# A change to a kernel

A Trainium2 kernel in raw Bass. Each change is traced through the code before it is run; then its result is given, and at the end why.

## The kernel

This version passes the check below. Parts that the changes do not touch are left out, as marked.

~~~python
import concourse.bass as bass
from concourse import mybir
from contextlib import ExitStack
NODES, D, EDGES = 6250, 64, 200000
P = 128
CHUNKS = 8
SLAB = CHUNKS * P
RING = 4
SLABS = -(-EDGES // (SLAB * RING)) * RING
TURNS = SLABS // RING
COLS = SLABS * CHUNKS
NP = 6400
DUMP = NP - P
ALIGN = 32
WINDOWS = DUMP // ALIGN + 1
BLK, SUB = 1280, 320
BLOCKS = NP // BLK
PUB = BLK // 2
TILES = PUB // P
PASSES = ("degree", "plain", "plain", "plain", "mlp", "plain")
HI = -(-NODES // P)
KEYS = 512
DTILES = NP // P
BATCH = 4
GROUPS = -(-NP * HI // (KEYS * BATCH)) * BATCH
SETS = -(-GROUPS // P)
QUAD = 4
KCOLS = COLS + QUAD
FAR = 4096.0
HALF, QUART = HI * P // 2, HI * P // 16
EPS_LN, EPS_H = 1e-5, 1e-7
class Steps:
    def __init__(self):
        self.base = 0
    def stage(self, turns, *names):
        base, n = self.base, len(names)
        self.base += turns * n
        return lambda turn, name: turn * n + (base + (names.index(name) + 1 if name else 0))
def gnn_kernel(nc, xT, src, dst, weight, eaT, consts, counts, small, mats, gamma_h, out):
    BF16, F16 = mybir.dt.bfloat16, mybir.dt.float16
    F32, I32 = mybir.dt.float32, mybir.dt.int32
    ALU = mybir.AluOpType
    ACT = mybir.ActivationFunctionType
    AX = mybir.AxisListType.X
    RMAX = bass.bass_isa.ReduceOp.max
    ds = bass.ds
    ctx = ExitStack()
    with ctx:
        def sb(name, shape, dt=F32):
            return ctx.enter_context(nc.sbuf_tensor(name, shape, dt))
        def sem(name):
            return ctx.enter_context(nc.semaphore(name))
        X = sb("X", [D, NP])
        ACC_full = sb("ACC", [P, NP])
        ACC = ACC_full[0:D, :]
        T12 = sb("T12", [P, 2 * NP])
        T1, T2 = T12[0:D, 0:NP], T12[0:D, NP:2 * NP]
        QW = T12[:, 0:WINDOWS * D]
        NORM_full = sb("NORM", [P, NP])
        NORM = NORM_full[0:D, :]
        DINV = sb("DINV", [D, NP])
# ... lines 62 to 68 left out
        WORK = sb("WORK", [P, 8192])
# ... lines 70 to 74 left out
        S = [WORK[0:D, i * BLK:(i + 1) * BLK] for i in range(6)]
# ... lines 76 to 82 left out
        nmx = WORK[:, 5000:5000 + SLABS]
        bi = WORK[:, 5200:5200 + SLABS].bitcast(I32)
        bf = WORK[:, 5400:5400 + SLABS]
        top = WORK[:, 5600:5601]
        topx = WORK[:, 5601:5602]
        topi = WORK[:, 5602:5603].bitcast(I32)
        lists = T12[:, 0:5 * KCOLS].rearrange("p (k c) -> p k c", k=5)
        key, low, wa, wb, wc = (T12[:, i * KCOLS:i * KCOLS + COLS] for i in range(5))
        gbase = T12[:, 7860:7860 + GROUPS]
        iota_h = T12[:, 8480:8480 + KEYS // 2].bitcast(F16)
        hot = T12[:, 8740:8740 + QUAD * KEYS // 2].bitcast(BF16).rearrange("p (s n) -> p s n", s=QUAD)
        planes = T12[:, 9764:9764 + QUAD * 4 * P // 2].bitcast(BF16).rearrange("p (s k n) -> p s k n", s=QUAD, k=4)
        q_key = T12[:, 11600:11600 + QUAD]
        q_low = T12[:, 11604:11604 + 3 * QUAD].rearrange("p (k c) -> p k c", k=3)
        q_wc = T12[:, 11616:11616 + QUAD]
        counts_out = ACC_full[:, 0:BATCH * KEYS].bitcast(BF16).rearrange("p (s n) -> p s n", s=2)
        dense_out = WORK[:, 0:2 * BATCH * KEYS].rearrange("p (s b n) -> p s b n", s=2, b=BATCH)
        ranges_sb = WORK[0:1, 4200:4200 + SETS * P * 4].bitcast(I32)
        kmax, kmin, mA, mB = (ACC_full[:, i * COLS:(i + 1) * COLS] for i in range(4))
        tri, one_sq, colno, farno = (T12[:, 11000:11128], T12[:, 11128:11256], NORM_full[:, 0:COLS], NORM_full[:, COLS:2 * COLS])
        rg = T12[:, 11300:11300 + 8 * 2 * SETS]
        g_lo, g_hi, g_n, g_off, g_first, g_last, g_tot, g_set = (rg[:, i * SETS:(i + 1) * SETS] for i in range(8))
        g_int = T12[:, 11500:11500 + SETS].bitcast(I32)
        rg_i = T12[:, 11400:11400 + 4 * SETS].bitcast(I32).rearrange("p (q k) -> p q k", k=4)
        src_f = NORM_full[:, 2 * COLS:3 * COLS]
        src_t = NORM_full[:, 3 * COLS:4 * COLS].bitcast(I32)
        iota_f = WORK[:, 5700:5700 + KEYS]
        part = WORK[:, 0:COLS // 2].bitcast(BF16)
        aw_sb = T12[:, 0:4 * (HALF // 2)].rearrange("p (s n) -> p s n", s=4)
        lt = WORK[:, 5000:5000 + 2 * D].rearrange("p (s f) -> p s f", s=2)
        cst = sb("cst", [P, 2 * P + 5 * D])
        ident, iota = cst[:, 0:P], cst[:, P:2 * P]
# ... lines 115 to 123 left out
        LA = WORK[0:D, 6 * BLK:6 * BLK + D]
        LT = WORK[0:D, 6 * BLK + D:6 * BLK + 2 * D]
        banks = ctx.enter_context(nc.psum_tensor("banks", [P, 8, 512], F32))
        A4 = banks[0:D, 0:4, 0:SUB]
        B4 = banks[0:D, 4:8, 0:SUB]
        table = nc.dram_tensor("table", [NP, D], F32).ap()
        ranges_dram = nc.dram_tensor("ranges", [SETS * P, 4], I32).ap()
        dense_w = nc.dram_tensor("dense_w", [GROUPS * KEYS, P], F32).ap()
        dense_c = nc.dram_tensor("dense_c", [P, GROUPS * KEYS], BF16).ap()
        qtable = nc.dram_tensor("qtable", [NP, D], F32).ap()
# ... lines 134 to 147 left out
        ea_loaded = [sem(f"ea_loaded{u}") for u in range(2)]
        turned_ready = sem("turned_ready")
        ohT_ready = sem("ohT_ready")
        z_ready = sem("z_ready")
        zsum_ready = sem("zsum_ready")
        h_ready = sem("h_ready")
        range_step = sem("range_step")
        ranges_stored, ranges_loaded = sem("ranges_stored"), sem("ranges_loaded")
        quad_taken = sem("quad_taken")
        wc_begun, wc_taken = sem("wc_begun"), sem("wc_taken")
        low_ready = [sem(f"low_ready{v}") for v in range(QUAD)]
        third_ready = [sem(f"third_ready{v}") for v in range(QUAD)]
        pair_ready = [sem(f"pair_ready{v}") for v in range(QUAD)]
        pair_free = [sem(f"pair_free{v}") for v in range(QUAD)]
        group_copied = sem("group_copied")
        batch_stored = sem("batch_stored")
        batches_free = sem("batches_free")
        tile_loaded = [sem(f"tile_loaded{u}") for u in range(4)]
        rows_taken = sem("rows_taken")
        tile_used = sem("tile_used")
        sweep_done = sem("sweep_done")
# ... lines 169 to 172 left out
        published = sem("published")
        q_loaded = sem("q_loaded")
        steps = Steps()
        at_setup = Steps().stage(1, "float", "pad", "negated", "slab_max", "all_max", "base_int", "base",
                                 "base_row", "base_float", "rel", "top", "all_top", "top_int", "round_count", "padded")
        at_range = Steps().stage(1, "low_i", "low", "hi_i", "hi", "key", "far", "neg", "part_a", "wa", "rest_a", "part_b", "wc",
                                 "wb", "kmax", "kmin", "positive", "last", "farno", "gbase", "iota",
                                 *[f"{n}{q}" for q in range(SETS) for n in ("below", "meets", "number", "hi", "distance", "lo")],
                                 "lo_pos", "lo_min", "one", "hi_one", "n", "n_up", "n_int", "n_quads", "quads", "before", "total", "tot", "set0",
                                 *[f"set{q}" for q in range(1, SETS)], "off_a", "first", "end", "four", "delta",
                                 "int0", "int1", "int2")
        at_deg = steps.stage(BLOCKS, "deg1", "deg0", "root0", "root1", "norm", "dinv")
        at_cheb = [steps.stage(1, "scaled", "done") for _ in range(3)]
        LN = ("mean", "centred", "squared", "var", "std", "inverse", "out")
        at_ln0 = steps.stage(BLOCKS, "product", "sum", *LN)
        at_c = steps.stage(1, "c1", "c1b", "c2", "c2b")
        at_P = steps.stage(2 * BLOCKS, "product")
        at_Q = steps.stage(2 * BLOCKS, "product")
        at_ln1 = steps.stage(BLOCKS, "product", "relu", "sum", *LN)
        at_m = []
        for _ in range(2):
# ... lines 194 to 209 left out
        def barrier(eng, n):
            eng.drain().then_inc(stage_done, 1)
            eng.wait_ge(stage_done, 5 * n)
        def begin(eng, at, i):
            if at(i, None):
                eng.wait_ge(node_step, at(i, None))
        def blk(t, i):
            return t[:, ds(i * BLK, BLK)]
        def sub(t, i, j):
            return t[:, ds(i * BLK + j * SUB, SUB)]
        def four(t):
            return t.rearrange("p (j n) -> p j n", j=4)
        def blk4(t, i):
            return four(blk(t, i))
        def quads_of(eng, g, n):
            bounds = ((0, GROUPS * COLS), (1, GROUPS * COLS), (-QUAD * GROUPS * COLS, COLS))
            return [eng.value_load(ranges_sb[0:1, ds(g * 4 + k, 1)], min_val=bounds[k][0], max_val=bounds[k][1]) for k in range(n)]
        def column_of(eng, q, delta):
            return nc.s_assert_within(eng.snap(q * QUAD + delta), 0, COLS - 1, skip_runtime_bounds_check_because="the ranges were made so")
        def slab_no(p, R, r, i, u):
            return (r + R * p) * SLABS + i * RING + u
        block = ctx.enter_context(nc.Block())
        @block.sync
        def _(sp):
            for to, of in ((dst_i, dst), (src_sb[:], src), (w_in, weight), (cst[:], consts), (X[:], xT),
                           (sm[:], small), (mat[:], mats), (gam[:], gamma_h), (colno, counts[:, 0:COLS]),
                           (tri, counts[:, COLS:COLS + P]), (one_sq, counts[:, COLS + P:COLS + 2 * P]),
                           (g_first, counts[:, COLS + 2 * P:COLS + 2 * P + SETS]), (iota_f, counts[:, COLS + 2 * P + SETS:])):
                sp.dma_start(to, of).then_inc(loaded, 16)
            count = [0, 0]
            def end():
                count[0] += 1
                barrier(sp, count[0])
            def publish(k, where):
                sp.wait_ge(rows_ready, 2 * BLOCKS * (k + 1))
                if where is None:
                    pass
                elif where is out:
                    full = NODES // P
                    sp.dma_start(out[0:full * P, :].rearrange("(t p) f -> p t f", p=P), rows[:, 0:full, :]).then_inc(published, 16)
                    sp.dma_start(out[full * P:NODES, :], rows[0:NODES - full * P, full, :]).then_inc(published, 16)
                    count[1] += 32
                else:
                    sp.dma_start(where.rearrange("(t p) f -> p t f", p=P), rows).then_inc(published, 16)
                    count[1] += 16
                if where is not None:
                    sp.wait_ge(published, count[1])
                end()
            sp.wait_ge(range_step, at_range(0, "int2"))
            sp.dma_start(ranges_dram.rearrange("(q p) k -> p q k", p=P), rg_i).then_inc(ranges_stored, 16)
            sp.wait_ge(ranges_stored, 16)
            sp.dma_start(ranges_sb, ranges_dram.rearrange("(a g) k -> a (g k)", a=1)).then_inc(ranges_loaded, 16)
            sp.wait_ge(ranges_loaded, 16)
            end()
            with sp.Fori(0, GROUPS // (2 * BATCH)) as i:
                for u in range(2):
                    sp.wait_ge(group_copied, i * (2 * BATCH) + (u + 1) * BATCH + 2)
                    sp.dma_start(dense_w[ds(i * (2 * BATCH * KEYS) + u * BATCH * KEYS, BATCH * KEYS), :]
                                 .rearrange("(b m j) l -> m b (j l)", b=BATCH, m=P), dense_out[:, u, :, :]).then_inc(batch_stored, 16)
                    sp.dma_start(dense_c[:, ds((i * 2 + u) * (BATCH * KEYS), BATCH * KEYS)], counts_out[:, u, :]).then_inc(batch_stored, 16)
                    sp.wait_ge(batch_stored, i * 64 + (u + 1) * 32)
                    sp.sem_inc(batches_free, 1)
            end()
            R = sp.value_load(rounds_i[0:1, 0:1], min_val=1, max_val=P)
# ... lines 274 to 284 left out
            windows = bass.AP(tensor=row.tensor, offset=row.offset, ap=[[D, P], [ALIGN * D, WINDOWS], [1, D]])
            sp.dma_start(QW.rearrange("p (j f) -> p j f", f=D), windows).then_inc(q_loaded, 16)
            sp.wait_ge(q_loaded, 16)
            end()
            with sp.Fori(0, R) as r:
                with sp.Fori(0, TURNS) as i:
                    for u in range(RING):
                        sp.wait_ge(slabs_free, slab_no(4, R, r, i, u) + 1 + (RING - 2))
                        sp.dma_start(ea_sb[:, u % 2, :], eaT[ds(i * RING + u, 1), :, :].rearrange("a f e -> f (a e)"))\
                          .then_inc(ea_loaded[u % 2], 16)
            end()
            end()
            for l in range(2):
                publish(5 + l, None)
                for sw in range(2):
                    with sp.Fori(0, DTILES // 2) as i:
                        for u in range(4):
                            sp.wait_ge(tile_used, i * 4 + ((2 * l + sw) * 2 * DTILES + u + 1))
                            sp.dma_start(aw_sb[:, u, :], dense_w[0:NP * HI, :].rearrange("(d h) l -> d (h l)", h=HI)[
                                ds(i * (2 * P) + u // 2 * P, P), sw * HALF + u % 2 * (HALF // 2):sw * HALF + (u % 2 + 1) * (HALF // 2)])\
# ... lines 305 to 316 left out
        def _(pool):
            count = [0]
            def end():
                count[0] += 1
                barrier(pool, count[0])
            pool.wait_ge(edges_step, at_setup(0, "slab_max"))
            nc.gpsimd.partition_all_reduce(nmx, nm, P, RMAX).then_inc(edges_step, 1)
            pool.wait_ge(edges_step, at_setup(0, "top"))
            nc.gpsimd.partition_all_reduce(topx, top, P, RMAX).then_inc(edges_step, 1)
            pool.wait_ge(range_step, at_range(0, "wb"))
            nc.gpsimd.partition_all_reduce(kmax, key, P, RMAX).then_inc(range_step, 1)
            nc.gpsimd.partition_all_reduce(kmin, neg, P, RMAX).then_inc(range_step, 1)
            pool.sem_inc(slabs_free, RING)
            pool.sem_inc(transposed, 2)
            for v in range(QUAD):
                pool.sem_inc(pair_free[v], 1)
            pool.sem_inc(pair_ready[QUAD - 1], 1)
            pool.sem_inc(third_ready[QUAD - 1], 1)
            pool.sem_inc(group_copied, 2)
            pool.sem_inc(batches_free, 2)
            pool.sem_inc(tile_used, 4)
            end()
            end()
            R = pool.value_load(rounds_i[0:1, 0:1], min_val=1, max_val=P)
            def gathers(p):
                with pool.Fori(0, R) as r:
                    with pool.Fori(0, TURNS) as i:
                        for u in range(RING):
                            pool.wait_ge(slabs_free, slab_no(p, R, r, i, u) + 1)
                            nc.gpsimd.tensor_copy(idx[:, u, :], src_sb[:, ds((i * RING + u) * CHUNKS, CHUNKS)]).then_inc(idx_ready, 1)
                            pool.wait_ge(idx_ready, slab_no(p - 1, R, r, i, u) + 1)
                            pool.sem_inc(slabs_begun, 1)
                            for c in range(CHUNKS):
                                nc.gpsimd.indirect_dma_start(
                                    out=g_sb[:, u, c * D:(c + 1) * D], out_offset=None, in_=table,
                                    in_offset=bass.IndirectOffsetOnAxis(ap=idx[:, u, c:c + 1], axis=0)).then_inc(gathered[u], 16)
# ... lines 353 to 381 left out
        def _(dve):
            V = nc.vector
            count = [0]
            def end():
                count[0] += 1
                barrier(dve, count[0])
            def did(ins):
                ins.then_inc(node_step, 1)
# ... lines 390 to 421 left out
            def ranges():
                at = lambda name: dve.wait_ge(range_step, at_range(0, name))
                fin = lambda ins: ins.then_inc(range_step, 1)
                fin(V.tensor_scalar(src_t, src_sb[:], P - 1, None, ALU.bitwise_and))
# ... lines 426 to 481 left out
                at("n")
                fin(V.tensor_scalar(g_n, g_n, float(QUAD - 1), None, ALU.add))
                at("n_up")
                fin(V.tensor_copy(g_int, g_n))
                at("n_int")
                fin(V.tensor_scalar(g_int, g_int, QUAD.bit_length() - 1, None, ALU.arith_shift_right))
                at("n_quads")
                fin(V.tensor_copy(g_n, g_int))
                at("total")
                fin(V.tensor_copy(g_tot, banks[:, 1, 0:SETS]))
                fin(V.memset(g_set, 0.0))
                for q in range(1, SETS):
                    at(f"set{q - 1}")
                    fin(V.tensor_tensor(g_set[:, q:q + 1], g_set[:, q - 1:q], g_tot[:, q - 1:q], ALU.add))
                at(f"set{SETS - 1}")
                fin(V.tensor_copy(g_off, banks[:, 0, 0:SETS]))
                at("off_a")
                fin(V.tensor_tensor(g_off, g_off, g_set, ALU.add))
                at("first")
                fin(V.tensor_tensor(g_tot, g_off, g_n, ALU.add))
                fin(V.tensor_scalar(g_hi, g_off, -float(QUAD), None, ALU.mult))
                at("four")
                fin(V.tensor_tensor(g_lo, g_lo, g_hi, ALU.add))
                at("delta")
                for k, v in enumerate((g_off, g_tot, g_lo)):
                    fin(V.tensor_copy(rg_i[:, :, k], v))
            def build_dense():
                with dve.Fori(0, GROUPS) as g:
                    first, past, delta = quads_of(dve, g, 3)
                    with dve.Fori(first, past) as q:
                        now = dve.snap(q + 1, min_val=1, max_val=GROUPS * COLS)
                        col = column_of(dve, q, delta)
                        dve.wait_ge(pair_ready[QUAD - 1], now)
                        V.tensor_copy(q_low, lists[:, 1:4, ds(col, QUAD)])
                        V.tensor_scalar(q_key, lists[:, 0, ds(col, QUAD)], gbase[:, ds(g, 1)], None, ALU.subtract).then_inc(quad_taken, 1)
                        dve.wait_ge(quad_taken, now)
                        for v in range(QUAD):
                            dve.wait_ge(pair_free[v], now)
                            V.tensor_scalar(planes[:, v, 0, :], iota_h[:, 0:P], q_low[:, 0, v:v + 1], None, ALU.is_equal).then_inc(low_ready[v], 1)
                            V.tensor_scalar(hot[:, v, :], iota_h, q_key[:, v:v + 1], None, ALU.is_equal)
                            dve.wait_ge(low_ready[v], now)
                            V.tensor_scalar(planes[:, v, 1, :], planes[:, v, 0, :], q_low[:, 1, v:v + 1], None, ALU.mult)
                            V.tensor_scalar(planes[:, v, 2, :], planes[:, v, 0, :], q_low[:, 2, v:v + 1], None, ALU.mult).then_inc(pair_ready[v], 1)
                end()
            def dense_pass(l):
                V.memset(ACC[:, 2 * HALF:NP], 0.0)
                for sw in range(2):
                    dve.wait_ge(tile_used, 4 + (2 * l + sw + 1) * 2 * DTILES)
                    V.tensor_copy(ACC[:, sw * HALF:(sw + 1) * HALF].rearrange("p (j n) -> p j n", j=8), banks[0:D, :, 0:QUART]).then_inc(sweep_copied, 1)
                end()
            def edge_pass(p, R):
                kind = PASSES[p]
# ... lines 534 to 536 left out
                dve.wait_ge(acc_cleared, p + 1)
                def one_hots(first, slot):
                    for c in range(CHUNKS):
                        last = V.tensor_scalar(oh[:, slot, c, :], iota, roff[:], rel[:, ds(first + c, 1)], ALU.add, ALU.is_equal)
                    last.then_inc(oh_ready, 1)
                with dve.Fori(0, R) as r:
                    dve.wait_ge(round_set, (R + 1) * (2 * p) + r * 2 + 2)
                    one_hots(0, 0)
                    with dve.Fori(0, TURNS) as i:
                        for u in range(RING):
# ... lines 547 to 554 left out
                            dve.wait_ge(slabs_free, n + RING)
                            V.tensor_tensor(ACC[:, ds(pos, P)], ACC[:, ds(pos, P)], banks[0:D, u % 2, 0:P], ALU.add).then_inc(slabs_free, 1)
                    dve.wait_ge(oh_ready, (r + R * p + 1) * (SLABS + 1))
                    V.tensor_scalar(roff[:], roff[:], float(P), None, ALU.add).then_inc(round_set, 1)
                    V.tensor_scalar(pos_i[:], pos_i[:], float(P), float(DUMP), ALU.add, ALU.min).then_inc(round_set, 1)
                end()
            def publish(k, make):
                for i in range(BLOCKS):
                    for u in range(2):
                        dve.wait_ge(transposed, i * 2 + (2 * BLOCKS * k + u + 1))
                        make(i, u, stage[:, u, :], ds(i * BLK + u * PUB, PUB)).then_inc(staged, 1)
                end()
            def scaled(a, b):
                return lambda i, u, to, cols: V.tensor_tensor(to, a[:, cols], b[:, cols], ALU.mult)
            def plain(a):
                return lambda i, u, to, cols: V.tensor_copy(to, a[:, cols])
            def product(at, bias):
                def make(i, u, to, cols):
                    dve.wait_ge(node_step, at(i * 2 + u, "product"))
                    of = banks[0:D, 2 * u:2 * u + 2, 0:SUB]
                    to = to.rearrange("p (j n) -> p j n", j=2)
                    return V.tensor_copy(to, of) if bias is None else V.tensor_scalar(to, of, bias, None, ALU.add)
                return make
            def layer_norm(at, first):
                for i in range(BLOCKS):
                    w = lambda name: dve.wait_ge(node_step, at(i, name))
                    first(i, w)
                    w("mean")
                    did(V.tensor_tensor(blk4(ACC, i), blk4(ACC, i), A4, ALU.subtract))
                    w("std")
                    did(V.reciprocal(S[1], S[1]))
                    w("inverse")
                    did(V.tensor_tensor(blk(X, i), blk(ACC, i), S[1], ALU.mult))
                end()
# ... lines 589 to 592 left out
            R = dve.value_load(rounds_i[0:1, 0:1], min_val=1, max_val=P)
# ... lines 594 to 611 left out
            def first0(i, w):
                w("product")
                did(V.scalar_tensor_tensor(blk4(ACC, i), A4, b0, blk4(X, i), ALU.add, ALU.add))
# ... lines 615 to 624 left out
            def first1(i, w):
                w("relu")
                did(V.tensor_tensor(blk(ACC, i), S[2], blk(X, i), ALU.add))
# ... lines 628 to 771 left out
        def _(act):
            C = nc.scalar
            count = [0]
            def end():
                count[0] += 1
                barrier(act, count[0])
            def did(ins):
                ins.then_inc(node_step, 1)
            def publish(k):
                for i in range(BLOCKS):
                    for u in range(2):
                        act.wait_ge(transposed, i * 2 + (2 * BLOCKS * k + u + 1 + 2))
                        C.activation(rows[:, ds(i * 2 * TILES + u * TILES, TILES), :],
                                     banks[:, 6 + u, 0:TILES * D].rearrange("p (t f) -> p t f", f=D), ACT.Copy).then_inc(rows_ready, 1)
                end()
            def layer_norm(at, first=None):
                for i in range(BLOCKS):
                    w = lambda name: act.wait_ge(node_step, at(i, name))
                    if first:
                        first(i, w)
                    w("centred")
                    did(C.activation(S[0], blk(ACC, i), ACT.Square))
                    w("var")
                    did(C.activation(four(S[1]), B4, ACT.Sqrt, bias=eps_c))
                end()
            end()
            def thirds(g):
                first, past, delta = quads_of(act, g, 3)
                with act.Fori(first, past) as q:
                    now = act.snap(q + 1, min_val=1, max_val=GROUPS * COLS)
                    col = column_of(act, q, delta)
                    act.wait_ge(third_ready[QUAD - 1], now)
                    act.sem_inc(wc_begun, 1)
                    C.activation(q_wc, lists[:, 4, ds(col, QUAD)], ACT.Copy).then_inc(wc_taken, 1)
                    act.wait_ge(wc_taken, now)
                    for v in range(QUAD):
                        act.wait_ge(low_ready[v], now)
                        C.activation(planes[:, v, 3, :], planes[:, v, 0, :], ACT.Copy, scale=q_wc[:, v:v + 1]).then_inc(third_ready[v], 1)
            def groups(i, ends):
                for u in range(2 * BATCH):
                    g = i * (2 * BATCH) + u
                    if not (ends and u == 2 * BATCH - 1):
                        thirds(g + 1)
                    b = u % BATCH
                    _, ended = quads_of(act, g, 2)
                    if b == 0:
                        act.wait_ge(batches_free, i * 2 + (u // BATCH + 1))
                    act.wait_ge(pair_free[QUAD - 1], ended + 1)
                    C.activation(dense_out[:, u // BATCH, b, :], banks[:, u % 2, :], ACT.Copy)
                    C.activation(counts_out[:, u // BATCH, b * KEYS:(b + 1) * KEYS], banks[:, 2 + u % 2, :], ACT.Copy).then_inc(group_copied, 1)
            thirds(0)
            with act.Fori(0, GROUPS // (2 * BATCH) - 1) as i:
                groups(i, False)
            groups(GROUPS // (2 * BATCH) - 1, True)
            end()
            R = act.value_load(rounds_i[0:1, 0:1], min_val=1, max_val=P)
            end()
            for i in range(BLOCKS):
                act.wait_ge(node_step, at_deg(i, "deg0"))
                did(C.activation(S[0], S[0], ACT.Sqrt))
                did(C.activation(S[1], S[1], ACT.Sqrt))
            end()
            for k in range(3):
# ... lines 835 to 842 left out
            with act.Fori(0, R) as r:
                with act.Fori(0, TURNS) as i:
                    for u in range(RING):
                        n = r * SLABS + i * RING + u
                        act.wait_ge(turned_ready, n + 1)
                        C.activation(ohT[:, 0:512], banks[:, 4, :], ACT.Copy)
                        C.activation(ohT[:, 512:1024], banks[:, 5, :], ACT.Copy).then_inc(ohT_ready, 1)
                        act.wait_ge(zsum_ready, n + 1)
                        C.activation(h_sb[:, u % 2, :], h_sb[:, u % 2, :], ACT.Relu).then_inc(h_ready, 1)
            end()
            def first1(i, w):
                w("product")
                did(C.activation(four(S[2]), A4, ACT.Relu, bias=c2))
            layer_norm(at_ln1, first1)
            for l in range(2):
                publish(5 + l)
                for sw in range(2):
                    with act.Fori(0, DTILES // 2) as i:
                        for v in range(2):
                            act.wait_ge(tile_used, i * 4 + ((2 * l + sw) * 2 * DTILES + 2 * v + 2))
                            C.activation(lt[:, v, :], rows[:, ds(i * 2 + v, 1), :], ACT.Copy).then_inc(rows_taken, 1)
                end()
                a1, a2, a3, a4, a5 = at_m[l]
# ... lines 866 to 922 left out
        def _(pe):
            T = nc.tensor
            count = [0]
            def end():
                count[0] += 1
                barrier(pe, count[0])
            def did(ins):
                ins.then_inc(node_step, 1)
            def edge_pass(p, R):
                kind = PASSES[p]
                with pe.Fori(0, R) as r:
                    with pe.Fori(0, TURNS) as i:
                        for u in range(RING):
# ... lines 936 to 938 left out
                            if kind == "mlp":
                                for c in range(CHUNKS):
                                    last = T.transpose(banks[:, 4 + c // 4, c % 4 * P:(c % 4 + 1) * P], oh[:, u % 2, c, :], ident)
                                last.then_inc(turned_ready, 1)
                                pos = pe.value_load(pos_i[0:1, ds(i * RING + u, 1)], min_val=0, max_val=DUMP)
                                pe.wait_ge(ohT_ready, m + 1)
                                pe.wait_ge(ea_loaded[u % 2], (r * (SLABS // 2) + i * (RING // 2) + (u // 2 + 1)) * 16)
                                for c in range(CHUNKS):
                                    z = banks[:, 2 + u % 2, c * D:(c + 1) * D]
                                    T.matmul(z, ohT[:, c * P:(c + 1) * P], QW[:, ds(pos * (D // ALIGN), D)], start=True, stop=False)
                                    last = T.matmul(z, ea_sb[:, u % 2, c * P:(c + 1) * P], W1c, start=False, stop=True)
                                last.then_inc(z_ready, 1)
                                pe.wait_ge(h_ready, m + 1)
                            elif kind == "plain":
                                pe.wait_ge(gathered[u], (((p - 1) * R + r) * TURNS + i + 1) * (16 * CHUNKS))
                            pe.wait_ge(slabs_free, n + 1 + (RING - 2))
                            for c in range(CHUNKS):
                                of = (ones128[:] if kind == "degree" else
                                      (g_sb[:, u, c * D:(c + 1) * D] if kind == "plain" else h_sb[:, u % 2, c * D:(c + 1) * D]))
                                last = T.matmul(banks[0:D, u % 2, 0:P], of, oh[:, u % 2, c, :], start=c == 0, stop=c == CHUNKS - 1)
                            last.then_inc(windows_ready, 1)
                end()
            def build_dense():
                def quad(q, u, begins):
                    now = pe.snap(q + 1, min_val=1, max_val=GROUPS * COLS)
                    for v in range(QUAD):
                        last_v = v == QUAD - 1
                        keys = hot[:, v, :].rearrange("p (m j) -> p j m", j=KEYS // P)
                        pe.wait_ge(pair_ready[v], now + 1 if last_v else now)
                        T.matmul(banks[:, 2 + u, :], planes[:, v, 0, :], hot[:, v, :], start=begins and v == 0, stop=False, skip_group_check=True)
                        pe.wait_ge(third_ready[v], now + 1 if last_v else now)
                        for j in range(KEYS // P):
                            for k in range(3):
                                last = T.matmul(banks[:, u, j * P:(j + 1) * P], keys[:, j, :], planes[:, v, 1 + k, :],
                                                start=begins and v == 0 and j == 0 and k == 0, stop=False, skip_group_check=True)
                        last.then_inc(pair_free[v], 1)
                with pe.Fori(0, GROUPS // 2) as i:
                    for u in range(2):
                        first, past = quads_of(pe, i * 2 + u, 2)
                        pe.wait_ge(group_copied, i * 2 + (u + 1))
                        quad(first, u, True)
                        with pe.If(past > first + 1):
                            with pe.Fori(first + 1, past) as q:
                                quad(q, u, False)
                end()
            def dense_pass(l):
                def tiles(sw, i, first):
                    for u in range(4):
                        if u % 2 == 0:
                            pe.wait_ge(rows_taken, i * 2 + ((2 * l + sw) * DTILES + u // 2 + 1))
                        pe.wait_ge(tile_loaded[u], i * 16 + ((2 * l + sw) * (DTILES // 2) + 1) * 16)
                        for j in range(4):
                            last = T.matmul(banks[0:D, u % 2 * 4 + j, 0:QUART], lt[:, u // 2, :], aw_sb[:, u, j * QUART:(j + 1) * QUART],
                                            start=first and u < 2, stop=False, skip_group_check=True)
                        last.then_inc(tile_used, 1)
                for sw in range(2):
                    if l or sw:
                        pe.wait_ge(sweep_copied, 2 * l + sw)
                    tiles(sw, 0, True)
                    with pe.Fori(1, DTILES // 2) as i:
                        tiles(sw, i, False)
                end()
            def publish(k, before=None):
                for i in range(BLOCKS):
                    for u in range(2):
# ... lines 1004 to 1009 left out
                        for t in range(TILES):
                            last = T.transpose(banks[:, 6 + u, t * D:(t + 1) * D], stage[:, u, t * P:(t + 1) * P], ident[0:D, 0:D])
                        last.then_inc(transposed, 1)
                end()
            def product(at, W):
                def before(i, u):
                    for j in range(2):
                        last = T.matmul(banks[0:D, 2 * u + j, 0:SUB], W, X[:, ds(i * BLK + u * PUB + j * SUB, SUB)], start=True, stop=True)
                    did(last)
                return before
            def times(to, W, of, start=True, stop=True):
                for j in range(4):
                    last = T.matmul(to[:, j, :], W, of(j), start=start, stop=stop)
                return last
            def many(to, i, pairs):
                for j in range(4):
                    for k, (W, a) in enumerate(pairs):
                        last = T.matmul(to[:, j, :], W, sub(a, i, j), start=k == 0, stop=k == len(pairs) - 1)
                return last
            def s_of(k):
                return lambda j: S[k][:, j * SUB:(j + 1) * SUB]
            def layer_norm(at, pairs=None):
                for i in range(BLOCKS):
                    w = lambda name: pe.wait_ge(node_step, at(i, name))
                    if pairs:
                        begin(pe, at, i)
                        did(many(A4, i, pairs))
                    w("sum")
                    did(times(A4, MEAN, lambda j: sub(ACC, i, j)))
                    w("squared")
                    did(times(B4, MEAN, s_of(0)))
                end()
            pe.wait_ge(range_step, at_range(0, "quads"))
            T.matmul(banks[:, 0, 0:SETS], tri, g_n, start=True, stop=True).then_inc(range_step, 1)
            T.matmul(banks[:, 1, 0:SETS], one_sq, g_n, start=True, stop=True).then_inc(range_step, 1)
            end()
            build_dense()
            R = pe.value_load(rounds_i[0:1, 0:1], min_val=1, max_val=P)
# ... lines 1048 to 1103 left out
def kernel(**inputs):
# ... lines 1105 to 1109 left out
    def columns(v, fill):
        padded = np.full(SLABS * SLAB, fill, v.dtype)
        padded[:EDGES] = v
        return np.ascontiguousarray(padded.reshape(COLS, P).T)
# ... lines 1114 to 1148 left out
    aps = {k: nc.dram_tensor("in_" + k, v.shape, mybir.dt.from_np(v.dtype), kind="ExternalInput").ap() for k, v in arrays.items()}
    out = nc.dram_tensor("out", (NODES, D), mybir.dt.float32, kind="ExternalOutput").ap()
# ... lines 1151 to 1154 left out
~~~

## The check

Each version is built for the chip and then run in the instruction-level simulator with its race detector on. The run must end, and the outputs must be finite and agree with the reference within bounds. A version can fail by a data race, a semaphore race, a deadlock, NaN or inf, wrong values, a read of memory that it has not written, or a refusal by the build. The simulator fills memory that was never written with NaN and refuses most reads of bytes that still belong to an earlier tile.

## Change 1, to the kernel above

~~~diff
--- before.py
+++ after.py
@@ -25,6 +25,8 @@
 GROUPS = -(-NP * HI // (KEYS * BATCH)) * BATCH
 SETS = -(-GROUPS // P)
 QUAD = 4
+QRING = 4
+SPAN = 8
 KCOLS = COLS + QUAD
 FAR = 4096.0
 HALF, QUART = HI * P // 2, HI * P // 16
@@ -92,9 +94,7 @@
         iota_h = T12[:, 8480:8480 + KEYS // 2].bitcast(F16)
         hot = T12[:, 8740:8740 + QUAD * KEYS // 2].bitcast(BF16).rearrange("p (s n) -> p s n", s=QUAD)
         planes = T12[:, 9764:9764 + QUAD * 4 * P // 2].bitcast(BF16).rearrange("p (s k n) -> p s k n", s=QUAD, k=4)
-        q_key = T12[:, 11600:11600 + QUAD]
-        q_low = T12[:, 11604:11604 + 3 * QUAD].rearrange("p (k c) -> p k c", k=3)
-        q_wc = T12[:, 11616:11616 + QUAD]
+        quads = T12[:, 11600:11600 + QRING * 5 * QUAD].rearrange("p (s k c) -> p s k c", s=QRING, k=5)
         counts_out = ACC_full[:, 0:BATCH * KEYS].bitcast(BF16).rearrange("p (s n) -> p s n", s=2)
         dense_out = WORK[:, 0:2 * BATCH * KEYS].rearrange("p (s b n) -> p s b n", s=2, b=BATCH)
         ranges_sb = WORK[0:1, 4200:4200 + SETS * P * 4].bitcast(I32)
@@ -102,6 +102,7 @@
         tri, one_sq, colno, farno = (T12[:, 11000:11128], T12[:, 11128:11256], NORM_full[:, 0:COLS], NORM_full[:, COLS:2 * COLS])
         rg = T12[:, 11300:11300 + 8 * 2 * SETS]
         g_lo, g_hi, g_n, g_off, g_first, g_last, g_tot, g_set = (rg[:, i * SETS:(i + 1) * SETS] for i in range(8))
+        g_all, g_allint = T12[:, 11510:11511], T12[:, 11511:11512].bitcast(I32)
         g_int = T12[:, 11500:11500 + SETS].bitcast(I32)
         rg_i = T12[:, 11400:11400 + 4 * SETS].bitcast(I32).rearrange("p (q k) -> p q k", k=4)
         src_f = NORM_full[:, 2 * COLS:3 * COLS]
@@ -154,9 +155,9 @@
         range_step = sem("range_step")
         ranges_stored, ranges_loaded = sem("ranges_stored"), sem("ranges_loaded")
         quad_taken = sem("quad_taken")
-        wc_begun, wc_taken = sem("wc_begun"), sem("wc_taken")
+        quads_begun = sem("quads_begun")
+        quad_used = sem("quad_used")
         low_ready = [sem(f"low_ready{v}") for v in range(QUAD)]
-        third_ready = [sem(f"third_ready{v}") for v in range(QUAD)]
         pair_ready = [sem(f"pair_ready{v}") for v in range(QUAD)]
         pair_free = [sem(f"pair_free{v}") for v in range(QUAD)]
         group_copied = sem("group_copied")
@@ -179,8 +180,8 @@
                                  "wb", "kmax", "kmin", "positive", "last", "farno", "gbase", "iota",
                                  *[f"{n}{q}" for q in range(SETS) for n in ("below", "meets", "number", "hi", "distance", "lo")],
                                  "lo_pos", "lo_min", "one", "hi_one", "n", "n_up", "n_int", "n_quads", "quads", "before", "total", "tot", "set0",
-                                 *[f"set{q}" for q in range(1, SETS)], "off_a", "first", "end", "four", "delta",
-                                 "int0", "int1", "int2")
+                                 *[f"set{q}" for q in range(1, SETS)], "all", "off_a", "first", "end", "four", "delta", "turns",
+                                 "int0", "int1", "int2", "turns_up", "turns_int", "turns_set")
         at_deg = steps.stage(BLOCKS, "deg1", "deg0", "root0", "root1", "norm", "dinv")
         at_cheb = [steps.stage(1, "scaled", "done") for _ in range(3)]
         LN = ("mean", "centred", "squared", "var", "std", "inverse", "out")
@@ -255,7 +256,7 @@
                 if where is not None:
                     sp.wait_ge(published, count[1])
                 end()
-            sp.wait_ge(range_step, at_range(0, "int2"))
+            sp.wait_ge(range_step, at_range(0, "turns_set"))
             sp.dma_start(ranges_dram.rearrange("(q p) k -> p q k", p=P), rg_i).then_inc(ranges_stored, 16)
             sp.wait_ge(ranges_stored, 16)
             sp.dma_start(ranges_sb, ranges_dram.rearrange("(a g) k -> a (g k)", a=1)).then_inc(ranges_loaded, 16)
@@ -330,12 +331,25 @@
             pool.sem_inc(transposed, 2)
             for v in range(QUAD):
                 pool.sem_inc(pair_free[v], 1)
-            pool.sem_inc(pair_ready[QUAD - 1], 1)
-            pool.sem_inc(third_ready[QUAD - 1], 1)
+            pool.sem_inc(quad_used, QRING)
             pool.sem_inc(group_copied, 2)
             pool.sem_inc(batches_free, 2)
             pool.sem_inc(tile_used, 4)
             end()
+            def take(q, g, col):
+                slot = q & (QRING - 1)
+                pool.wait_ge(quad_used, q + 1)
+                pool.sem_inc(quads_begun, 1)
+                nc.gpsimd.tensor_copy(quads[:, ds(slot, 1), 1:5, :].rearrange("p s k c -> p (s k) c"), lists[:, 1:5, ds(col, QUAD)])
+                nc.gpsimd.tensor_tensor(quads[:, ds(slot, 1), 0, :].rearrange("p s c -> p (s c)"), lists[:, 0, ds(col, QUAD)],
+                                        gbase[:, ds(g, 1)].to_broadcast([P, QUAD]), ALU.subtract).then_inc(quad_taken, 1)
+            with pool.Fori(0, GROUPS) as g:
+                first, past, delta = quads_of(pool, g, 3)
+                with pool.Fori(first, past) as q:
+                    take(q, g, column_of(pool, q, delta))
+            _, past = quads_of(pool, GROUPS - 1, 2)
+            for k in range(QRING - 1):
+                take(pool.snap(past + k, min_val=0, max_val=GROUPS * COLS), 0, 0)
             end()
             R = pool.value_load(rounds_i[0:1, 0:1], min_val=1, max_val=P)
             def gathers(p):
@@ -494,6 +508,7 @@
                     at(f"set{q - 1}")
                     fin(V.tensor_tensor(g_set[:, q:q + 1], g_set[:, q - 1:q], g_tot[:, q - 1:q], ALU.add))
                 at(f"set{SETS - 1}")
+                fin(V.tensor_tensor(g_all, g_set[:, SETS - 1:SETS], g_tot[:, SETS - 1:SETS], ALU.add))
                 fin(V.tensor_copy(g_off, banks[:, 0, 0:SETS]))
                 at("off_a")
                 fin(V.tensor_tensor(g_off, g_off, g_set, ALU.add))
@@ -503,25 +518,32 @@
                 at("four")
                 fin(V.tensor_tensor(g_lo, g_lo, g_hi, ALU.add))
                 at("delta")
+                fin(V.tensor_scalar(g_all, g_all, float(QRING - 1 - (SETS * P - GROUPS)), None, ALU.add))
                 for k, v in enumerate((g_off, g_tot, g_lo)):
                     fin(V.tensor_copy(rg_i[:, :, k], v))
+                at("turns")
+                fin(V.tensor_copy(g_allint, g_all))
+                at("turns_up")
+                fin(V.tensor_scalar(g_allint, g_allint, QRING.bit_length() - 1, None, ALU.arith_shift_right))
+                at("turns_int")
+                fin(V.tensor_copy(rg_i[0:1, 0, 3:4], g_allint[0:1, :]))
             def build_dense():
-                with dve.Fori(0, GROUPS) as g:
-                    first, past, delta = quads_of(dve, g, 3)
-                    with dve.Fori(first, past) as q:
-                        now = dve.snap(q + 1, min_val=1, max_val=GROUPS * COLS)
-                        col = column_of(dve, q, delta)
-                        dve.wait_ge(pair_ready[QUAD - 1], now)
-                        V.tensor_copy(q_low, lists[:, 1:4, ds(col, QUAD)])
-                        V.tensor_scalar(q_key, lists[:, 0, ds(col, QUAD)], gbase[:, ds(g, 1)], None, ALU.subtract).then_inc(quad_taken, 1)
+                turns = dve.value_load(ranges_sb[0:1, 3:4], min_val=GROUPS // QRING, max_val=GROUPS * COLS // QRING)
+                with dve.Fori(0, turns) as i:
+                    for s in range(QRING):
+                        now = dve.snap(i * QRING + (s + 1), min_val=1, max_val=GROUPS * COLS)
                         dve.wait_ge(quad_taken, now)
                         for v in range(QUAD):
+                            q_key, q_low, *q_w = (quads[:, s, k, v:v + 1] for k in range(5))
                             dve.wait_ge(pair_free[v], now)
-                            V.tensor_scalar(planes[:, v, 0, :], iota_h[:, 0:P], q_low[:, 0, v:v + 1], None, ALU.is_equal).then_inc(low_ready[v], 1)
-                            V.tensor_scalar(hot[:, v, :], iota_h, q_key[:, v:v + 1], None, ALU.is_equal)
+                            V.tensor_scalar(planes[:, v, 0, :], iota_h[:, 0:P], q_low, None, ALU.is_equal).then_inc(low_ready[v], 1)
+                            last = V.tensor_scalar(hot[:, v, :], iota_h, q_key, None, ALU.is_equal)
                             dve.wait_ge(low_ready[v], now)
-                            V.tensor_scalar(planes[:, v, 1, :], planes[:, v, 0, :], q_low[:, 1, v:v + 1], None, ALU.mult)
-                            V.tensor_scalar(planes[:, v, 2, :], planes[:, v, 0, :], q_low[:, 2, v:v + 1], None, ALU.mult).then_inc(pair_ready[v], 1)
+                            for k in range(3):
+                                last = V.tensor_scalar(planes[:, v, 1 + k, :], planes[:, v, 0, :], q_w[k], None, ALU.mult)
+                            last.then_inc(pair_ready[v], 1)
+                        dve.wait_ge(pair_ready[QUAD - 1], now)
+                        dve.sem_inc(quad_used, 1)
                 end()
             def dense_pass(l):
                 V.memset(ACC[:, 2 * HALF:NP], 0.0)
@@ -795,34 +817,15 @@
                     did(C.activation(four(S[1]), B4, ACT.Sqrt, bias=eps_c))
                 end()
             end()
-            def thirds(g):
-                first, past, delta = quads_of(act, g, 3)
-                with act.Fori(first, past) as q:
-                    now = act.snap(q + 1, min_val=1, max_val=GROUPS * COLS)
-                    col = column_of(act, q, delta)
-                    act.wait_ge(third_ready[QUAD - 1], now)
-                    act.sem_inc(wc_begun, 1)
-                    C.activation(q_wc, lists[:, 4, ds(col, QUAD)], ACT.Copy).then_inc(wc_taken, 1)
-                    act.wait_ge(wc_taken, now)
-                    for v in range(QUAD):
-                        act.wait_ge(low_ready[v], now)
-                        C.activation(planes[:, v, 3, :], planes[:, v, 0, :], ACT.Copy, scale=q_wc[:, v:v + 1]).then_inc(third_ready[v], 1)
-            def groups(i, ends):
+            with act.Fori(0, GROUPS // (2 * BATCH)) as i:
                 for u in range(2 * BATCH):
-                    g = i * (2 * BATCH) + u
-                    if not (ends and u == 2 * BATCH - 1):
-                        thirds(g + 1)
                     b = u % BATCH
-                    _, ended = quads_of(act, g, 2)
+                    _, past = quads_of(act, i * (2 * BATCH) + u, 2)
                     if b == 0:
                         act.wait_ge(batches_free, i * 2 + (u // BATCH + 1))
-                    act.wait_ge(pair_free[QUAD - 1], ended + 1)
+                    act.wait_ge(pair_free[QUAD - 1], past + 1)
                     C.activation(dense_out[:, u // BATCH, b, :], banks[:, u % 2, :], ACT.Copy)
                     C.activation(counts_out[:, u // BATCH, b * KEYS:(b + 1) * KEYS], banks[:, 2 + u % 2, :], ACT.Copy).then_inc(group_copied, 1)
-            thirds(0)
-            with act.Fori(0, GROUPS // (2 * BATCH) - 1) as i:
-                groups(i, False)
-            groups(GROUPS // (2 * BATCH) - 1, True)
             end()
             R = act.value_load(rounds_i[0:1, 0:1], min_val=1, max_val=P)
             end()
@@ -962,24 +965,30 @@
                 def quad(q, u, begins):
                     now = pe.snap(q + 1, min_val=1, max_val=GROUPS * COLS)
                     for v in range(QUAD):
-                        last_v = v == QUAD - 1
                         keys = hot[:, v, :].rearrange("p (m j) -> p j m", j=KEYS // P)
-                        pe.wait_ge(pair_ready[v], now + 1 if last_v else now)
+                        pe.wait_ge(pair_ready[v], now)
                         T.matmul(banks[:, 2 + u, :], planes[:, v, 0, :], hot[:, v, :], start=begins and v == 0, stop=False, skip_group_check=True)
-                        pe.wait_ge(third_ready[v], now + 1 if last_v else now)
                         for j in range(KEYS // P):
                             for k in range(3):
                                 last = T.matmul(banks[:, u, j * P:(j + 1) * P], keys[:, j, :], planes[:, v, 1 + k, :],
                                                 start=begins and v == 0 and j == 0 and k == 0, stop=False, skip_group_check=True)
                         last.then_inc(pair_free[v], 1)
-                with pe.Fori(0, GROUPS // 2) as i:
-                    for u in range(2):
-                        first, past = quads_of(pe, i * 2 + u, 2)
-                        pe.wait_ge(group_copied, i * 2 + (u + 1))
-                        quad(first, u, True)
-                        with pe.If(past > first + 1):
-                            with pe.Fori(first + 1, past) as q:
-                                quad(q, u, False)
+                with pe.Fori(0, GROUPS // SPAN) as i:
+                    first, = quads_of(pe, i * SPAN, 1)
+                    past = quads_of(pe, i * SPAN + (SPAN - 1), 2)[1]
+                    with pe.If(past < first + (SPAN + 1)):
+                        for u in range(SPAN):
+                            pe.wait_ge(group_copied, i * SPAN + (u + 1))
+                            quad(first + u, u % 2, True)
+                    with pe.Else():
+                        with pe.Fori(0, SPAN // 2) as j:
+                            for u in range(2):
+                                first, past = quads_of(pe, i * SPAN + j * 2 + u, 2)
+                                pe.wait_ge(group_copied, i * SPAN + j * 2 + (u + 1))
+                                quad(first, u, True)
+                                with pe.If(past > first + 1):
+                                    with pe.Fori(first + 1, past) as q:
+                                        quad(q, u, False)
                 end()
             def dense_pass(l):
                 def tiles(sw, i, first):
~~~

### Trace

1. Hunks in order.
 - QRING = 4 and SPAN = 8 are added.
 - q_key, q_low and q_wc give way to `quads`, T12 columns 11600 to 11680, four slots.
 - g_all and g_allint are added at 11510 and 11511.
 - wc_begun, wc_taken and third_ready go; quads_begun and quad_used come.
 - at_range gains "all", "turns", "turns_up", "turns_int" and "turns_set"; SP waits for "turns_set".
 - Pool seeds quad_used and copies quads in `take`, ending with three extra takes.
 - DVE computes a turn count into rg_i[0,0,3], and build_dense loops over turns of four quads, making all four planes.
 - ACT keeps only the PSUM evacuation.
 - PE drops its offsets and gains an eight-group path.

2. Sizes. SLABS = 49*4 = 196, COLS = 1568, KCOLS = 1572, HI = 49. GROUPS = 154*4 = 616, SETS = 5, so SETS*P = 640. 616/8 = 77 exactly. In T12, lists end at 7860, gbase at 8476, iota_h at 8736, hot at 9764, planes at 10788. rg spans 11300 to 11380, rg_i 11400 to 11420, g_int 11500 to 11505. The new ranges are disjoint from all of these.

3. Range steps. After set4, the fins are "all" (g_all), "off_a", "first", "end", "four", "delta", "turns", int0 to int2, "turns_up", "turns_int", "turns_set". This matches the name list. Is g_tot overwritten before g_all reads it? Its write as "end" comes after `at("first")`, whose count includes "all". g_all is rewritten after `at("delta")`. The float-to-int copy, shift and final copy each wait on their predecessor. rg_i[0,0,3] goes to ranges_dram row 0, column 3, hence to ranges_sb index 3, the word DVE loads. The word has a writer.

4. Turn count. Let Q be the quads of groups 0 to 615. g_all sums 640 groups, then adds 3-(640-616) = -21. With one quad in each of the 24 trailing groups this gives Q+3, and the shift by 2 gives ceil(Q/4). The lines that fix those 24 counts are in ranges, left out. At Q = 616 the result is 619>>2 = 154, equal to the minimum declared in value_load.

5. Pool ring. For q = 0 to 3, `pool.wait_ge(quad_used, q + 1)` is met by the seed 4. For q = 4 it needs 5, thus DVE finished quad 0, in slot 0. Is DVE done reading then? It waits `pair_ready[QUAD - 1]` >= now, raised by the last multiply of v = 3, before `sem_inc(quad_used, 1)`. The Trainium skill gives VectorE a strict FIFO, so earlier readers precede it. quad_taken sits on the second Pool operation; each core does its own partitions in turn, and neither operation reads the other's output. The GpSimd operands are SBUF only. The last take, q = Q+2, needs Q-1 finished quads, which DVE supplies. The ring closes.

6. Operand views. `quads[:, ds(slot, 1), 1:5, :]` is merged as "(s k)": s has count 1 and step 20, while k covers 4*4 = 16. With count 1 the merge addresses correctly; whether the rearrange accepts it is builder behaviour, on which no verdict rests.

7. DVE body. Plane 0 is followed by low_ready, waited at now, before the three multiplies. Plane 3 was made by ACT with the same scale; now pair_ready[v] follows all three, so PE's removed third_ready wait is covered. pair_ready[3] lost its seed, and PE's `now + 1 if last_v` became now, consistently. Plane reuse is guarded by pair_free[v] >= now: seed 1 plus one per PE quad.

8. PE and ACT. On the short path, past < first+9 over eight groups with at least one quad each means exactly eight quads, so `quad(first + u, u % 2, True)` is right. For i = 0, u = 2 the wait is group_copied >= 3, meaning group 0 is copied from the same banks; for i = 76, u = 7 it is >= 616, meaning seed 2 plus 614 copies. ACT waits pair_free[3] >= past+1, all quads of its group. Bank reuse holds on both paths.

9. The last turn. DVE executes 4*ceil(Q/4) quads, PE executes exactly Q. Can padding quads all get pair_free? After PE ends, each pair_free[v] is 1+Q. The first padding quad, q = Q, waits for Q+1 and passes. The second, q = Q+1, waits `dve.wait_ge(pair_free[v], now)` with now = Q+2. No printed PE instruction raises it again: both PE paths stop at past, and Pool's extra takes raise only quads_begun and quad_taken.

10. By residue. Q = 616: no padding, ends. Q = 619: one padding quad, ends. Q = 618: 155 turns run q = 0 to 619; q = 619 needs 620 while pair_free stops at 619. Q = 617: q = 618 needs 619 while pair_free stops at 618. In both cases DVE never reaches `end()`, and the other engines stay in their barrier at 5*n. The hang holds for Q mod 4 equal to 1 or 2.

11. Which residue? A group of 512 keys covers about 10.4 destinations, or about 11.4 touched, near 360 edges if dst is sorted and degrees vary. That is about 3 to 4 columns, with a few groups reaching a fifth and taking two quads. Q would be a little over 616 with no printed line rounding it to a multiple of four. The inputs are not shown, so the residue stays open. If each group took all 392 quads, Q would be divisible by 4 and the run would end.

12. Weighing. The ring, the step order and the PSUM reuse close. The one printed fault is the padded DVE turn waiting for PE completions that do not exist; it depends on the total, not on the schedule. Two of four residues hang, and nothing guards them. A hang in build_dense is the narrow forecast; a pass remains nearly as likely if the drawn total is 0 or 3 modulo 4.

Verdict before the run: it deadlocks (chance of passing: 45 in 100).

### Result

The version deadlocked.

~~~text
DeadlockException: Deadlock detected!
simulate(): machine quiescent with 17 timeline(s) still parked — deadlock:
  core 0 I-128: parked on SemWait { wait: SyncWait { sync_type: semaphore, id: 103, ant_name: Some("stage_done"), wait_mode: sem_ge_imm, wait_value: Some(10), wait_reg: None }, receive_overhead_ns: 0 }
  core 0 I-2022: parked on SemWait { wait: SyncWait { sync_type: semaphore, id: 138, ant_name: Some("pair_free0"), wait_mode: sem_ge_reg, wait_value: None, wait_reg: Some("DVE_tmp_2018") }, receive_overhead_ns: 7 }
  core 0 I-5938: parked on SemWait { wait: SyncWait { sync_type: semaphore, id: 103, ant_name: Some("stage_done"), wait_mode: sem_ge_imm, wait_value: Some(10), wait_reg: None }, receive_overhead_ns: 4 }
[cut]
~~~

## Trying a fix

Steps 9 and 10: the padding wait is the line on `pair_free0`, through register `DVE_tmp_2018`. `stage_done` at 10 is the second barrier. PE must supply two more increments per `pair_free[v]`, after its last real quad's increment. The message is cut.

~~~diff
--- before.py
+++ after.py
@@ -990,4 +990,8 @@
                                     with pe.Fori(first + 1, past) as q:
                                         quad(q, u, False)
+                _, past = quads_of(pe, GROUPS - 1, 2)
+                for v in range(QUAD):
+                    pe.wait_ge(pair_free[v], past + 1)
+                    pe.sem_inc(pair_free[v], QRING - 2)
                 end()
             def dense_pass(l):
~~~

Each `pair_free[v]` ends at Q+3, which is what the third padding quad needs. The PE wait for Q+1 orders the extra increments after those that DVE and ACT count, so no wait passes early. Pool supplies Q+3 takes, and `pair_ready[QUAD - 1]` separates successive DVE padding writes. The remaining risk is the left-out trailing group counts, or a later fault that the hang hid. Chance of passing: 84 in 100.

The patched version passed the check.

The pass bears out steps 9 and 10: two further increments per `pair_free[v]`, ordered after the last real quad's, let the padded turn end. This cures the fault; the patched version was not run on a chip. It gives up nothing of the change: the added waits stand after PE's last quad. Pool could raise the same counts after its extra takes, with the same wait. Two are the most that the padding can need: Q mod 4 equal to 1 needs both, and Q mod 4 equal to 2 needs only one, so the try's "must supply two more" holds for the first case alone. These counts rest on step 4, whose range lines are left out.

## Why change 1 failed

The rule is that a wait for at least a count can end only if the increments sent to that semaphore reach the count. It comes from the code and the message; a chip would hang too (not run). In the starting kernel the same wait was safe: DVE looped over `first` to `past` per group, exactly as PE does, so each wait had its increment.

The trace in hindsight. The forecast was right. Step 9 decided it: after PE ends, "each pair_free[v] is 1+Q", while q = Q+1 needs Q+2. Step 10's cases recount correctly: Q = 617 and 618 both give 155 turns, and stop at q = 618 and q = 619.

Steps 9 and 10 hold. Step 4 rested on the left-out range lines for the 24 trailing groups, and step 11 guessed at sorted, varying destinations ("if dst is sorted and degrees vary"). If step 4's count holds, the residue left open there is now narrowed to 1 or 2; which of the two is not printed. The patched version covers both.

To carry over. When a consumer loop is rounded up to whole ring turns, compare its last padded trip's wait on every semaphore with the producer's final count, including those raised by an engine that still runs the exact total.
